# A change to a kernel

A Trainium2 kernel in raw Bass. Each change is traced through the code before it is run; then its result is given, and at the end why.

## The inputs

From the reference program:

~~~python
kernel_name = 'mk_prb_d1_jaxref_r4_ea4e85'
~~~

The reference program's inputs, by name, type and shape:

~~~text
L0_attn_x: float32 [16, 512, 256]
L0_attn_wq: float32 [256, 8, 128]
L0_attn_wk: float32 [256, 8, 128]
L0_attn_wv: float32 [256, 8, 128]
L0_attn_wo: float32 [8, 128, 256]
L0_ffn_k0: bool [512, 1024]
L0_ffn_k1: bool [1024, 1024]
L0_ffn_k2: bool [1024, 256]
L0_ffn_s0: float32 []
L0_ffn_s1: float32 []
L0_ffn_s2: float32 []
~~~

## The kernel

This version passes the check below. Parts that the changes do not touch are left out, as marked.

~~~python
from contextlib import ExitStack
import concourse.bass as bass
from concourse import mybir
F32 = mybir.dt.float32
F16 = mybir.dt.float16
I32 = mybir.dt.int32
U8 = mybir.dt.uint8
F8 = mybir.dt.float8e5
ALU = mybir.AluOpType
ACT = mybir.ActivationFunctionType
AX = mybir.AxisListType
NB = 16
T = 512
M = 256
H = 8
G = NB * H
EPS = 1e-5
HI, LO = 0, 1
WIDTH = [128 * (i + 1) for i in range(4)]
S_OFF = {3: 0, 2: 512, 0: 896, 1: 1024}
S_FILLS = [(3,), (2, 0), (1,)]
SQUARE = {3: (0, 0, 4), 2: (0, 1, 4), 1: (1, 0, 2), 0: (1, 1, 2)}
SQ_AT = [0, 2048]
SQ_SIZE = [1024, 512]
PV_RUNS = [(0, 0, 2, 4), (1, 0, 2, 4), (2, 0, 2, 4), (3, 0, 3, 4), (0, 1, 0, 2), (1, 1, 1, 2)]
ORING = 8
TRING = 3
FIRST = 2
LAST = ((-1, range(0, 5)), (0, range(5, 7)), (1, range(7, 8)))
DELAY = dict(hi=0, lo=10, swap=2, straight=8, crossed=8, qhi=22, qhi_w=11, qlo=32, bias=0, exp=10, exp_i=0,
             inv=22, high=24, high_i=5, low=38, low_i=3, turned=42, x_hi=40, x_lo=50, x_turned=61)
class Queue:
    def __init__(self, sem):
        self.items, self.sem, self.count, self.seen = [], sem, 0, {}
    def wait(self, *events):
        for sem, value in events:
            if self.seen.get(id(sem), 0) < value:
                self.seen[id(sem)] = value
                self.items.append(lambda e, s=sem, v=value: e.wait_ge(s, v))
    def put(self, make, signal=True):
        if not signal:
            self.items.append(make)
            return None
        self.count += 1
        self.items.append(lambda e: make(e).then_inc(self.sem, 1))
        return (self.sem, self.count)
    def dma(self, make, sem, value):
        self.items.append(lambda e: make(e).then_inc(sem, 16))
        return (sem, value)
    def play(self, e):
        for item in self.items:
            item(e)
def block_kernel(nc, x, wq, wk, wv, wo, k0, k1, k2, s3, cosT, sinT, out):
    ctx = ExitStack()
    with ctx:
        def sb(name, shape, dt=F32):
            return ctx.enter_context(nc.sbuf_tensor(name, shape, dt))
        def sem(name):
            return ctx.enter_context(nc.semaphore(name))
        W = {n: sb("w" + n, [128, 2, 2048], F16) for n in "qkvo"}
        W0 = sb("w0", [128, 2, 1024], F8)
        W1 = sb("w1", [128, 8, 1024], F16)
        W2 = sb("w2", [128, 8, 256], F8)
        COS = sb("cos", [128, T])
        SIN = sb("sin", [128, T])
        MASK = sb("mask", [128, T])
        ID = sb("ident", [128, 128])
        X = sb("xnat", [128, 2, 4, M])
        XP = sb("xp", [128, 2, 4, M], F16)
        XT = sb("xT", [128, 2, 2, 4, 2, 128], F16)
        QK = sb("qk", [128, 2, 4, T], F16)
        TA = sb("ta", [128, TRING, T])
        TB = sb("tb", [128, TRING, T])
        V = sb("v", [128, 2, 4, 1024], F16)
        O = sb("o", [128, ORING, 2, T], F16)
        P = sb("p", [128, 2, 1280])
        PH = sb("ph", [128, 2, 3072], F16)
        PT = sb("pt", [128, 24, 128], F16)
        H0 = sb("h0", [128, 2, 8, T], F16)
        H1 = sb("h1", [128, 2, 8, T], F16)
        BN = sb("bn", [128, 2, 4, 6])
        MV = sb("mv", [128, 2, 4, 2])
        VE = sb("ve", [128, 2, 4])
        RS = sb("rs", [128, 2, 4])
        HALF = sb("half", [128, 4])
        LESS = sb("less", [128, 1])
        MX = sb("mx", [128, 4, 4])
        NM = sb("nm", [128, 4, 4])
        SM = sb("sm", [128, 4, 4])
        RI = sb("ri", [128, 4, 4])
        RK = sb("rk", [128, 4, 4])
        S3 = sb("s3", [128, 3])
        DG = sb("dg", [128, 4])
        AR = sb("ar", [128, 4])
        P2 = sb("p2", [128, 4])
        KN = sb("kn", [128, 4])
        SG = sb("sg", [128, 8])
        SC = sb("sc", [128, 8])
        AM = P[:, 1, 0:256].rearrange("p (i n) -> p i n", i=2)
        ONES = P[:, 1, 256:384]
        BANK = [ctx.enter_context(nc.psum_tensor(f"bank{i}", [128, 512], F32)) for i in range(8)]
        def xn(b):
            if b == 0:
                return XP[:].rearrange("p s t m -> p (s t m)").bitcast(F32).rearrange("p (t m) -> p t m", t=4)
            return XT[:, b % 2].rearrange("p s t c n -> p (s t c n)").bitcast(F32).rearrange("p (t m) -> p t m", t=4)
        stage = {
            "q": V[:, 0].rearrange("p a b -> p (a b)").bitcast(F32),
# ... lines 108 to 116 left out
        sp = Queue(None)
# ... lines 118 to 120 left out
        s_xt = sem("s_xt")
        s_x = [sem("s_x0"), sem("s_x1")]
        s_first = sem("s_first")
        s_pt = sem("s_pt")
        s_out = [[sem(f"s_out{i}{f}") for f in range(2)] for i in range(2)]
        done = {}
        def x_load(b):
            if b >= 2:
                for f in range(2):
                    sp.wait(done["out", b - 2, f])
            src = x[b].rearrange("(t p) m -> p t m", p=128)
            done["x", b] = sp.dma(lambda e: e.dma_start(X[:, b % 2], src), s_x[b % 2], 16 * (b // 2 + 1))
        def w_load(n, src):
            done["w_in", n] = sp.dma(lambda e: e.dma_start(stage3[n] if n != "o" else stage[n].rearrange("p (h m) -> p h m", h=H), src),
                                     s_w[n], 16)
        def k_load(i, dst, src):
            done["k_in", i] = sp.dma(lambda e: e.dma_start(
                dst.bitcast(I32).rearrange("p (c n) -> p c n", c=src.shape[0] // 128),
                src.rearrange("(c p) n -> p c n", p=128)), s_k[i], 16)
        first = x[0].rearrange("(t p) m -> p t m", p=128)
# ... lines 141 to 152 left out
        def last_load():
            sp.wait(done["k0_diff", 0], done["k0_diff", 1])
            w_load("o", wo.rearrange("h d m -> d h m"))
# ... lines 156 to 202 left out
        def largest(i, n):
            dve.wait(done["w_in", n], done["am_zero"])
            done["largest", i] = dve.put(lambda e: e.tensor_reduce(AM[:, i // 2, i % 2:i % 2 + 1], stage3[n], AX.XY, ALU.max,
                                                                   apply_absolute_value=True))
        def turn_largest(i):
            pe.wait(done["largest", i], done["largest", i + 1], done["am_zero"], done["ident"])
            f = Fill(("am", i))
            f.mm((0, 128), AM[:, i // 2], ID[:], True, True)
            f.end([("am_max", i)])
            dve.wait(done[f.key])
            done["am_max", i] = dve.put(lambda e: e.tensor_reduce(AR[:, i:i + 1], f.ps[:, 0:128], AX.X, ALU.max))
        def powers(i, least):
# ... lines 215 to 220 left out
            a = dve.put(lambda e: e.tensor_scalar(DG[:, i:i + 2], ID[:, 0:2], AR[:, i + 1:i + 2], 2.0 ** -6,
                                                  ALU.mult, ALU.mult))
            pe.wait(a, done["ones"])
            f = Fill(("p2", i))
            f.mm((0, 2), ONES, DG[:, i:i + 2], True, True)
            f.end([("KN", i)])
            dve.wait(done[f.key])
            a = dve.put(lambda e: e.tensor_scalar(P2[:, i:i + 2], f.ps[:, 0:2], 1.0, None, ALU.mult))
            dve.wait(a)
            done["KN", i] = dve.put(lambda e: e.reciprocal(KN[:, i:i + 2], P2[:, i:i + 2]))
        def split_w(n, i, part, parts):
            c = 1 if n == "o" else 2
            w = 2048 // c // parts
            src = stage3[n][:, :, part * w:part * w + w]
            dst = [W[n][:, s, :].rearrange("p (c n) -> p c n", c=c)[:, :, part * w:part * w + w] for s in (HI, LO)]
            act.wait(done["KN", i - i % 2], done["w_in", n])
            hi = act.put(lambda e: e.activation(dst[HI], src, ACT.Copy, scale=KN[:, i:i + 1]))
            dve.wait(hi)
            done["W", n, part] = dve.put(lambda e: e.scalar_tensor_tensor(
                dst[LO], src, KN[:, i:i + 1], dst[HI], ALU.mult, ALU.subtract))
# ... lines 241 to 255 left out
        def halves(v, half):
            return v.rearrange("p (c n) -> p c n", c=2)[:, :, half * 512:half * 512 + 512]
# ... lines 258 to 266 left out
        def convert_k1(q, first, last):
            q.wait(done["k1_signs"], done["k_in", 1])
            for n in range(first, last):
                src = K1S[:, n * 1024:(n + 1) * 1024]
                if q is pool:
                    done["W1", n] = q.put(lambda e, n=n, src=src: e.tensor_scalar(
                        W1[:, n, :], src, SG[:, 3:4], SG[:, 4:5], ALU.mult, ALU.add))
                else:
                    done["W1", n] = q.put(lambda e, n=n, src=src: e.activation(
                        W1[:, n, :], src, ACT.Identity, scale=SG[:, 3:4], bias=SG[:, 4:5]))
        def convert_k2():
            act.wait(done["k_in", 2], done["less"])
            done["W2"] = act.put(lambda e: e.activation(
                W2[:].rearrange("p c n -> p (c n)"), K2S[:, 0:2048], ACT.Identity, scale=2.0, bias=LESS[:],
                saturate=False))
        fills = [0]
        users = [[] for _ in range(8)]
        clock = [0.0]
        later = []
        def at(delay, fn):
            later.append((clock[0] + delay, fn))
            later.sort(key=lambda item: item[0])
        def run_due():
            while later and later[0][0] <= clock[0]:
                later.pop(0)[1]()
        def need(key):
            while key not in done:
                later.pop(0)[1]()
            return done[key]
        class Fill:
            def __init__(self, key):
                self.bank = fills[0] % 8
                fills[0] += 1
                self.ps = BANK[self.bank]
                for k in users[self.bank]:
                    pe.wait(need(k))
                self.key, self.todo = key, []
            def mm(self, cols, lhsT, rhs, start, stop):
                self.todo.append(lambda e: e.matmul(self.ps[:, cols[0]:cols[1]], lhsT, rhs, start=start, stop=stop))
                clock[0] += max(cols[1] - cols[0], 128) / 512
            def turn(self, cols, src):
                self.todo.append(lambda e: e.transpose(self.ps[:, cols[0]:cols[1]], src, ID[:]))
                clock[0] += 0.4
            def wait(self, *events):
                self.todo.append(events)
            def begin(self, count=None):
                for make in self.todo[:count]:
                    if isinstance(make, tuple):
                        pe.wait(*make)
                    else:
                        pe.put(make, signal=False)
                self.todo = self.todo[count:] if count else []
            def end(self, read_by):
                self.begin(-1)
                done[self.key] = pe.put(self.todo[-1])
                users[self.bank] = read_by
            def group(self, cols, pairs):
                for n, (l, r) in enumerate(pairs):
                    self.mm(cols, l, r, n == 0, n == len(pairs) - 1)
        def split(f, hi_out, lo_out, hi_key, lo_key, scale=1.0, relu=False, free=(), cols=(0, 512)):
            src = f.ps[:, cols[0]:cols[1]]
            if len(hi_out.shape) == 3:
                src = src.rearrange("p (t n) -> p t n", n=hi_out.shape[2])
            def hi():
                act.wait(done[f.key], *[need(k) for k in free])
                func = ACT.Relu if relu else ACT.Copy
                done[hi_key] = act.put(lambda e: e.activation(hi_out, src, func, scale=scale))
            def lo():
                dve.wait(done[hi_key])
                if relu:
                    done[lo_key] = dve.put(lambda e: e.scalar_tensor_tensor(lo_out, src, 0.0, hi_out, ALU.max,
                                                                            ALU.subtract))
                else:
                    done[lo_key] = dve.put(lambda e: e.scalar_tensor_tensor(lo_out, src, scale, hi_out, ALU.mult,
                                                                            ALU.subtract))
            at(DELAY["hi"], hi)
            at(DELAY["lo"], lo)
        def three(a, b):
            return [(a(HI), b(HI)), (a(HI), b(LO)), (a(LO), b(HI))]
        def first_T():
            pe.wait(done["ident"])
            fs = [Fill(("T", c)) for c in range(2)]
            for t in range(4):
                pe.wait(done["xn", 0, t])
                for c, f in enumerate(fs):
                    f.turn((t * 128, t * 128 + 128), xn(0)[:, t, c * 128:c * 128 + 128])
                    if t < 3:
                        f.begin()
                    else:
                        f.end([("xT", 0, c)])
            for c, f in enumerate(fs):
                split(f, XT[:, 0, HI, :, c, :], XT[:, 0, LO, :, c, :], ("xT_hi", c), ("xT", 0, c))
        def norm_T(b):
            def hi():
                act.wait(done["xn", b])
                act.wait(done["xT", b - 1, 0] if b >= 2 else done["T", 1])
                done["xp", b, HI] = act.put(lambda e: e.activation(XP[:, HI], xn(b), ACT.Copy))
            def lo():
                dve.wait(done["xp", b, HI])
                done["xp", b, LO] = dve.put(lambda e: e.tensor_tensor(XP[:, LO], xn(b), XP[:, HI], ALU.subtract))
            def turned():
                sp.wait(done["xp", b, LO])
                done["xT", b, 0] = done["xT", b, 1] = sp.dma(lambda e: e.dma_start_transpose(
                    XT[:, b % 2].rearrange("p s t c n -> p (s t c) n"), XP[:].rearrange("p s t m -> p (s t m)")),
                    s_xt, 16 * b)
            at(DELAY["x_hi"], hi)
            at(DELAY["x_lo"], lo)
# ... lines 374 to 410 left out
            def lo_part():
                dve.wait(need(("qk_hi", n)))
                done["qk_lo", n] = dve.put(lambda e: e.tensor_tensor(lo, ta, hi, ALU.subtract))
# ... lines 414 to 418 left out
        def scores(g):
# ... lines 420 to 445 left out
            def bias():
                dve.wait(need(("max", g, 1)))
                done["bias", g] = dve.put(lambda e: e.tensor_scalar(NM[:, g % 4, :], MX[:, g % 4, :], SC[:, 1:2], None,
                                                                    ALU.mult))
            def exp_of(i):
                act.wait(need(("bias", g)))
                v = P[:, r, S_OFF[i]:S_OFF[i] + WIDTH[i]]
                done["exp", g, i] = act.put(lambda e: e.activation(
                    v, v, ACT.Exp, bias=NM[:, g % 4, i:i + 1], scale=SC[:, 0:1], accum_out=SM[:, g % 4, i:i + 1]))
# ... lines 455 to 460 left out
            def high(i):
                pool.wait(need(("inv_k", g)))
                if g < 2:
                    pool.wait(done["W", "v", 0], done["W", "v", 1])
                if g >= 2:
                    pool.wait(need(("pt", g - 2)))
                v = P[:, r, S_OFF[i]:S_OFF[i] + WIDTH[i]]
                done["P_hi", g, i] = pool.put(lambda e: e.tensor_scalar(
                    part(r, i, HI), v, RI[:, g % 4, i:i + 1], 4096.0, ALU.mult, ALU.mult))
            def low(i):
                dve.wait(need(("P_hi", g, i)))
                v = P[:, r, S_OFF[i]:S_OFF[i] + WIDTH[i]]
                done["P_lo", g, i] = dve.put(lambda e: e.scalar_tensor_tensor(
                    part(r, i, LO), v, RK[:, g % 4, i:i + 1], part(r, i, HI), ALU.mult, ALU.subtract))
            def turned():
                sp.wait(need(("P_lo", g, 0)), done["pad"])
                if g:
                    sp.wait(done["PV", g - 1])
                else:
                    sp.wait(done["W2"])
                for q in range(2):
                    a, n = SQ_AT[q], 2 * SQ_SIZE[q]
                    done["pt", g] = sp.dma(lambda e, a=a, n=n: e.dma_start_transpose(
                        PT[:, a // 128:(a + n) // 128, :], PH[:, r, a:a + n]), s_pt, 32 * (g + 1))
            at(DELAY["bias"], bias)
            at(DELAY["inv"], inverse)
            for n, i in enumerate((3, 2, 1, 0)):
                at(DELAY["exp"] + n * DELAY["exp_i"], lambda i=i: exp_of(i))
                at(DELAY["high"] + n * DELAY["high_i"], lambda i=i: high(i))
                at(DELAY["low"] + n * DELAY["low_i"], lambda i=i: low(i))
            if g:
                turns[g] = turned
            else:
                at(DELAY["turned"], turned)
        turns = {}
        def part(r, i, s):
            q, row, n = SQUARE[i]
            a = SQ_AT[q] + s * SQ_SIZE[q] + row * n * 128
            return PH[:, r, a:a + WIDTH[i]]
        def staged(s):
            if s < 4:
                return [("W1", k) for k in range(8)]
            return [("W", "o", p) for p in range(2)]
        def values(g):
            b, h = divmod(g, H)
            pe.wait(need(("pt", g)))
            pe.wait(*[need(("vp", b, h // 4, t, LO)) for t in range(4)])
            f = Fill(("PV", g))
            for n, (j, q, i0, i1) in enumerate(PV_RUNS):
                keys = 4 if q == 0 else 2
                base = SQ_AT[q] // 128
                def turned(s):
                    at_ = [base + s * SQ_SIZE[q] // 128 + SQUARE[i][1] * keys + j for i in range(i0, i1)]
                    if len(at_) == 1:
                        return PT[:, at_[0], :]
                    return PT[:, at_[0]:(at_[1] - 1 if at_[1] else None):-keys, :]
                for m, (l, v) in enumerate(three(lambda s: V[:, s, j, h * 128:h * 128 + 128], turned)):
                    f.mm((128 * i0, 128 * i1), l, v, n == 0 and m == 0, n == 5 and m == 2)
            s = g % ORING
            f.end([("o", g, LO)])
            free = [("proj", (g - ORING) // H, 1)] if g >= ORING else staged(s)
# ... lines 522 to 524 left out
        def v_proj(b, grp, t):
            pe.wait(need(("W", "v", grp)), need(("xT", b, 0)), need(("xT", b, 1)))
            f = Fill(("v", b, grp, t))
            pairs = []
            for c in range(2):
                pairs += three(lambda s: XT[:, b % 2, s, t, c, :],
                               lambda s: W["v"][:, s, c * 1024 + grp * 512:c * 1024 + grp * 512 + 512])
            f.group((0, 512), pairs)
            f.end([("vp", b, grp, t, LO)])
            free = [("PV", 8 * (b - 1) + 4 * grp + 3)] if b else [("W", n, p) for n in "qk" for p in range(4)]
            split(f, V[:, HI, t, grp * 512:grp * 512 + 512], V[:, LO, t, grp * 512:grp * 512 + 512],
                  ("vp", b, grp, t, HI), ("vp", b, grp, t, LO), scale=2.0 ** -6, free=free)
        def layer0(b, n):
            pe.wait(done["W0", n // 4])
            f = Fill(("l0", b, n))
            for c in range(2):
                f.wait(need(("xT", b, c)))
                for s in (HI, LO):
                    f.mm((0, 512), W0[:, c, n * 128:n * 128 + 128], XT[:, b % 2, s, :, c, :], c + s == 0, c + s == 2)
            f.end([("h0", b, n, LO)])
            free = [("l1", b - 1, 7)] if b else []
            split(f, H0[:, HI, n, :], H0[:, LO, n, :], ("h0", b, n, HI), ("h0", b, n, LO), relu=True, free=free)
        def layer1(b, n):
            f = Fill(("l1", b, n))
            for k in range(8):
                f.wait(done["W1", k], need(("h0", b, k, LO)))
                for s in (HI, LO):
                    f.mm((0, 512), W1[:, k, n * 128:n * 128 + 128], H0[:, s, k, :], k + s == 0, k + s == 8)
            f.end([("h1", b, n, LO)])
            free = [("l2", b - 1, 1)] if b else []
            split(f, H1[:, HI, n, :], H1[:, LO, n, :], ("h1", b, n, HI), ("h1", b, n, LO), relu=True, free=free)
        def layer2(b, u):
            pe.wait(done["W2"], *[need(("h1", b, k, LO)) for k in range(8)])
            f = Fill(("l2", b, u))
            for t in range(2):
                q = (2 * u + t) * 128
                f.group((256 * t, 256 * t + 256), [(H1[:, s, k, q:q + 128], W2[:, k, :]) for k in range(8)
                                                   for s in (HI, LO)])
            f.end([("ffn", b, u)])
            v = X[:, b % 2, 2 * u:2 * u + 2, :].rearrange("p t m -> p (t m)")
            def add():
                dve.wait(done[f.key], done["ffn_scale"])
                done["ffn", b, u] = dve.put(lambda e: e.scalar_tensor_tensor(v, f.ps[:, :], FS, v, ALU.mult, ALU.add))
            at(0, add)
        def proj_mm(f, b, q, cols, heads):
            for h in heads:
                s = (8 * b + h) % ORING
                f.wait(need(("o", 8 * b + h, LO)))
                for n, (l, r) in enumerate(three(lambda part: O[:, s, part, q * 128:q * 128 + 128],
                                                 lambda part: W["o"][:, part, h * 256:h * 256 + 256])):
                    f.mm(cols, l, r, h == 0 and n == 0, h == H - 1 and n == 2)
        def finish(f, b, q, width, key):
            n = width // 256
            v = X[:, b % 2, q:q + n, :].rearrange("p t m -> p (t m)")
            dve.wait(done[f.key], need(("ffn", b, q // 2)), done["attn_scale"])
            done[key] = dve.put(lambda e: e.scalar_tensor_tensor(v, f.ps[:, 0:width], AS, v, ALU.mult, ALU.add))
        def send(b, u):
# ... lines 582 to 612 left out
        FS, AS = SC[:, 5:6], SC[:, 6:7]
        fillers = {}
        def add_filler(slot, order, job):
            fillers.setdefault(slot, []).append((order, job))
        for b in range(NB):
            z = 8 * b
            last = b == NB - 1
            if b:
                for n in range(8):
                    add_filler((z if b > 1 else 4) - 2 + n // 4, n % 4, lambda n=n, b=b: layer0(b, n))
                for t, (slot, order) in enumerate(((-2, 4), (0, 0), (0, 2), (0, 3))):
                    add_filler(z + slot, order, lambda b=b, t=t: v_proj(b, 0, t))
            else:
                for t in range(4):
                    add_filler(0, 4, lambda t=t: v_proj(0, 0, t))
            for n, slot in enumerate((0, 2, 2, 3, 4, 4, 5, 5)):
                if last:
                    slot = (0, 1, 2, 3, 4, 5, 5, 6)[n]
                elif b == 0:
                    if n < FIRST:
                        continue
                    slot = (-2, -2, -2, -2, -1, 0, 1, 1)[n]
                elif b == 1:
                    slot = (-3, -3, -2, -1, -1, 3, 4, 5)[n]
                add_filler(z + slot, 1 if n < 5 else 3, lambda b=b, n=n: layer1(b, n))
            for t, (slot, order) in enumerate(((3, 0), (3, 2), (3, 3), (4, 2))):
                add_filler(z + slot, order, lambda b=b, t=t: v_proj(b, 1, t))
            for k in range(2):
                add_filler(z + (7 if last else 6 + k if b else 2 + 2 * k), 5, lambda b=b, k=k: layer2(b, k))
        for slot, heads in LAST:
            add_filler(G + slot, 4, lambda heads=heads: proj_last(heads))
        def normal(b):
            norm(b)
            at(20, lambda: norm_apply(b))
            norm_T(b)
# ... lines 648 to 660 left out
        sign_k0(1)
        pool.wait(done["xn", 0])
        convert_k1(pool, 0, 5)
        convert_k1(act, 5, 8)
        largest(0, "q")
        largest(1, "k")
        for n in range(8):
            layer0(0, n)
# ... lines 669 to 677 left out
        done["scale"] = dve.put(lambda e: e.tensor_scalar(SC[:, 1:2], SC[:, 0:1], -1.0, None, ALU.mult))
        layer1(0, 1)
        run_due()
        for g in range(-2, G + 2):
# ... lines 682 to 693 left out
                normal(1)
            if g == -2:
                convert_k2()
                at(3, lambda: largest(2, "v"))
                at(9, lambda: largest(3, "o"))
            if g == -1:
                split_w("q", 0, 1, 4)
                split_w("k", 1, 1, 4)
                for p in (2, 3):
                    at(3 + 12 * (p - 2), lambda p=p: split_w("q", 0, p, 4))
                    at(3 + 12 * (p - 2), lambda p=p: split_w("k", 1, p, 4))
            if g == 0:
                at(30, lambda: split_w("o", 3, 0, 2))
            if g == 2:
                split_w("o", 3, 1, 2)
                done["attn_scale"] = dve.put(lambda e: e.tensor_scalar(SC[:, 6:7], P2[:, 2:3], P2[:, 3:4], None,
# ... lines 710 to 740 left out
        block = ctx.enter_context(nc.Block())
        @block.sync
        def _(e):
            sp.play(e)
        @block.gpsimd
        def _(e):
            pool.play(e)
        @block.scalar
        def _(e):
            act.play(e)
        @block.vector
        def _(e):
            dve.play(e)
        @block.tensor
        def _(e):
            pe.play(e)
def kernel(L0_attn_x, L0_attn_wq, L0_attn_wk, L0_attn_wv, L0_attn_wo, L0_ffn_k0, L0_ffn_k1, L0_ffn_k2,
# ... lines 758 to 774 left out
    for name, a in arrays.items():
        a = np.ascontiguousarray(a)
        maps["in_" + name] = a
        args.append(nc.dram_tensor("in_" + name, a.shape, mybir.dt.from_np(a.dtype), kind="ExternalInput").ap())
    args.append(nc.dram_tensor("out_0", (NB, T, M), F32, kind="ExternalOutput").ap())
# ... lines 780 to 783 left out
~~~

## The check

Each version is built for the chip and then run in the instruction-level simulator with its race detector on. The run must end, and the outputs must be finite and agree with the reference within bounds. A version can fail by a data race, a semaphore race, a deadlock, NaN or inf, wrong values, a read of memory that it has not written, or a refusal by the build. The simulator fills memory that was never written with NaN and refuses most reads of bytes that still belong to an earlier tile. The race detector takes semaphore waits and drains, with what follows from them, as order. Queue order serves between TensorE's matmuls and transposes, except in the row-tile case below; on another engine it does not order a compute instruction's write after an earlier compute instruction's read, whatever the distance. It also counts as data races, when nothing orders them, two engines on one PSUM bank and 32-partition quadrant, reads included; two matmuls from different row tiles of one tiling mode into one bank and quadrant; and two Pool instructions in which different Q7 cores both read or both write the same 16 partitions, the cores being counted from each operand's start partition. A wait on an engine's compute instruction covers its earlier compute instructions. Most reads of SBUF or PSUM bytes last written under another tensor's name are refused, padding included.

## Change 1, to the kernel above

~~~diff
--- before.py
+++ after.py
@@ -25,10 +25,16 @@
 PV_RUNS = [(0, 0, 2, 4), (1, 0, 2, 4), (2, 0, 2, 4), (3, 0, 3, 4), (0, 1, 0, 2), (1, 1, 1, 2)]
 ORING = 8
 TRING = 3
+PRODUCTS = {1: (0, 2), 2: (1, 0), 3: (6, 1), 4: (2, 6), 5: (3, 3), 6: (4, 5), 7: (5, 4)}
+V_FIRST = ((-3, 4), (-2, 4), (-1, 4), (0, 0))
+V_REST = ((-1, 4), (-1, 4), (0, 0), (0, 2))
+S_FIRST = ((-3, 1), (-2, 1), (-1, 1), (0, 1), (2, 1), (4, 3), (5, 1), (5, 3))
+S_REST = ((0, 5), (2, 1), (2, 3), (3, 5), (4, 3), (4, 5), (5, 1), (5, 3))
+S_LAST = ((0, 5), (2, 3), (3, 5), (4, 3), (4, 5), (5, 3), (6, 1), (6, 3))
 FIRST = 2
 LAST = ((-1, range(0, 5)), (0, range(5, 7)), (1, range(7, 8)))
 DELAY = dict(hi=0, lo=10, swap=2, straight=8, crossed=8, qhi=22, qhi_w=11, qlo=32, bias=0, exp=10, exp_i=0,
-             inv=22, high=24, high_i=5, low=38, low_i=3, turned=42, x_hi=40, x_lo=50, x_turned=61)
+             differ=4, keep_hi=5, keep_lo=10, t_hi=20, t_lo=26, add=3, inv=22, high=24, high_i=5, low=38, low_i=3, turned=42, x_hi=40, x_lo=50, x_turned=61)
 class Queue:
     def __init__(self, sem):
         self.items, self.sem, self.count, self.seen = [], sem, 0, {}
@@ -59,14 +65,14 @@
             return ctx.enter_context(nc.semaphore(name))
         W = {n: sb("w" + n, [128, 2, 2048], F16) for n in "qkvo"}
         W0 = sb("w0", [128, 2, 1024], F8)
-        W1 = sb("w1", [128, 8, 1024], F16)
+        WA = sb("wa", [128, 7, 4, 512], F8)
         W2 = sb("w2", [128, 8, 256], F8)
         COS = sb("cos", [128, T])
         SIN = sb("sin", [128, T])
         MASK = sb("mask", [128, T])
         ID = sb("ident", [128, 128])
         X = sb("xnat", [128, 2, 4, M])
-        XP = sb("xp", [128, 2, 4, M], F16)
+        RT = sb("rt", [128, 8, 256])
         XT = sb("xT", [128, 2, 2, 4, 2, 128], F16)
         QK = sb("qk", [128, 2, 4, T], F16)
         TA = sb("ta", [128, TRING, T])
@@ -76,7 +82,7 @@
         P = sb("p", [128, 2, 1280])
         PH = sb("ph", [128, 2, 3072], F16)
         PT = sb("pt", [128, 24, 128], F16)
-        H0 = sb("h0", [128, 2, 8, T], F16)
+        HB = sb("hb", [128, 7, 2, 4, 256], F16)
         H1 = sb("h1", [128, 2, 8, T], F16)
         BN = sb("bn", [128, 2, 4, 6])
         MV = sb("mv", [128, 2, 4, 2])
@@ -96,12 +102,21 @@
         KN = sb("kn", [128, 4])
         SG = sb("sg", [128, 8])
         SC = sb("sc", [128, 8])
+        XP = RT[:, 0:4].rearrange("p a b -> p (a b)").bitcast(F16).rearrange("p (s t m) -> p s t m", s=2, t=4)
+        S5 = RT[:, 6:8].rearrange("p a b -> p (a b)")
+        PTS = [PT[:], RT[:, 0:6].rearrange("p a b -> p (a b)").bitcast(F16).rearrange("p (a b) -> p a b", a=24)]
+        flat = HB[:].rearrange("p a b c d -> p (a b c d)")
+        H0 = flat[:, 0:8192].rearrange("p (s k n) -> p s k n", s=2, k=8)
+        W1F = [flat[:, 8192:14336].rearrange("p (k n) -> p k n", k=6),
+               RT[:, 4:8].rearrange("p a b -> p (a b)").bitcast(F16).rearrange("p (k n) -> p k n", k=2)]
+        def w1(k, n=1):
+            return W1F[0][:, k:k + n, :] if k < 6 else W1F[1][:, k - 6:k - 6 + n, :]
         AM = P[:, 1, 0:256].rearrange("p (i n) -> p i n", i=2)
         ONES = P[:, 1, 256:384]
         BANK = [ctx.enter_context(nc.psum_tensor(f"bank{i}", [128, 512], F32)) for i in range(8)]
         def xn(b):
             if b == 0:
-                return XP[:].rearrange("p s t m -> p (s t m)").bitcast(F32).rearrange("p (t m) -> p t m", t=4)
+                return RT[:, 0:4]
             return XT[:, b % 2].rearrange("p s t c n -> p (s t c n)").bitcast(F32).rearrange("p (t m) -> p t m", t=4)
         stage = {
             "q": V[:, 0].rearrange("p a b -> p (a b)").bitcast(F32),
@@ -207,7 +222,7 @@
         def turn_largest(i):
             pe.wait(done["largest", i], done["largest", i + 1], done["am_zero"], done["ident"])
             f = Fill(("am", i))
-            f.mm((0, 128), AM[:, i // 2], ID[:], True, True)
+            f.mm((0, 128), AM[:, i // 2], ID[:])
             f.end([("am_max", i)])
             dve.wait(done[f.key])
             done["am_max", i] = dve.put(lambda e: e.tensor_reduce(AR[:, i:i + 1], f.ps[:, 0:128], AX.X, ALU.max))
@@ -222,7 +237,7 @@
                                                   ALU.mult, ALU.mult))
             pe.wait(a, done["ones"])
             f = Fill(("p2", i))
-            f.mm((0, 2), ONES, DG[:, i:i + 2], True, True)
+            f.mm((0, 2), ONES, DG[:, i:i + 2])
             f.end([("KN", i)])
             dve.wait(done[f.key])
             a = dve.put(lambda e: e.tensor_scalar(P2[:, i:i + 2], f.ps[:, 0:2], 1.0, None, ALU.mult))
@@ -270,16 +285,34 @@
                 src = K1S[:, n * 1024:(n + 1) * 1024]
                 if q is pool:
                     done["W1", n] = q.put(lambda e, n=n, src=src: e.tensor_scalar(
-                        W1[:, n, :], src, SG[:, 3:4], SG[:, 4:5], ALU.mult, ALU.add))
+                        w1(n)[:, 0], src, SG[:, 3:4], SG[:, 4:5], ALU.mult, ALU.add))
                 else:
                     done["W1", n] = q.put(lambda e, n=n, src=src: e.activation(
-                        W1[:, n, :], src, ACT.Identity, scale=SG[:, 3:4], bias=SG[:, 4:5]))
+                        w1(n)[:, 0], src, ACT.Identity, scale=SG[:, 3:4], bias=SG[:, 4:5]))
+        def block(i):
+            for k in (0, 2):
+                src = w1(4 * (i > 0) + k, 2)[:, :, 512 * (i == 2):512 * (i == 2) + 512]
+                act.wait(*[done["W1", 4 * (i > 0) + k + d] for d in range(2)])
+                done["WA", i] = act.put(lambda e, k=k, src=src: e.activation(
+                    WA[:, i, k:k + 2, :], src, ACT.Copy, saturate=False))
+        def combine(i):
+            for k in (0, 2):
+                a11, a21 = w1(k, 2)[:, :, 0:512], w1(k, 2)[:, :, 512:1024]
+                a12, a22 = w1(4 + k, 2)[:, :, 0:512], w1(4 + k, 2)[:, :, 512:1024]
+                a, b, op = {3: (a21, a22, ALU.add), 4: (WA[:, 3, k:k + 2, :], a11, ALU.subtract),
+                            5: (a11, a21, ALU.subtract), 6: (a12, WA[:, 4, k:k + 2, :], ALU.subtract)}[i]
+                pool.wait(*[done["W1", n] for n in range(8)])
+                if i in (4, 6):
+                    pool.wait(done["WA", {4: 3, 6: 4}[i]])
+                done["WA", i] = pool.put(lambda e, k=k, a=a, b=b, op=op: e.tensor_tensor(
+                    WA[:, i, k:k + 2, :], a, b, op, saturate=False))
         def convert_k2():
             act.wait(done["k_in", 2], done["less"])
             done["W2"] = act.put(lambda e: e.activation(
                 W2[:].rearrange("p c n -> p (c n)"), K2S[:, 0:2048], ACT.Identity, scale=2.0, bias=LESS[:],
                 saturate=False))
-        fills = [0]
+        banks = list(range(8))
+        filled = [False] * 8
         users = [[] for _ in range(8)]
         clock = [0.0]
         later = []
@@ -294,18 +327,27 @@
                 later.pop(0)[1]()
             return done[key]
         class Fill:
-            def __init__(self, key):
-                self.bank = fills[0] % 8
-                fills[0] += 1
+            def __init__(self, key, seeded=False, hold=False):
+                self.bank = next(i for i in banks if filled[i] or not seeded)
+                banks.remove(self.bank)
+                self.hold = hold
+                if not hold:
+                    banks.append(self.bank)
                 self.ps = BANK[self.bank]
-                for k in users[self.bank]:
-                    pe.wait(need(k))
+                self.free_by = users[self.bank]
+                if not seeded:
+                    for k in self.free_by:
+                        pe.wait(need(k))
+                self.first, self.columns, self.seeded = not seeded, 0, seeded
                 self.key, self.todo = key, []
-            def mm(self, cols, lhsT, rhs, start, stop):
-                self.todo.append(lambda e: e.matmul(self.ps[:, cols[0]:cols[1]], lhsT, rhs, start=start, stop=stop))
+            def mm(self, cols, lhsT, rhs, skip=False):
+                first, self.first = self.first, False
+                self.columns = max(self.columns, cols[1])
+                self.todo.append(lambda e, stop=False: e.matmul(
+                    self.ps[:, cols[0]:cols[1]], lhsT, rhs, start=first, stop=stop, skip_group_check=skip))
                 clock[0] += max(cols[1] - cols[0], 128) / 512
             def turn(self, cols, src):
-                self.todo.append(lambda e: e.transpose(self.ps[:, cols[0]:cols[1]], src, ID[:]))
+                self.todo.append(lambda e, stop=False: e.transpose(self.ps[:, cols[0]:cols[1]], src, ID[:]))
                 clock[0] += 0.4
             def wait(self, *events):
                 self.todo.append(events)
@@ -316,19 +358,26 @@
                     else:
                         pe.put(make, signal=False)
                 self.todo = self.todo[count:] if count else []
+            def mark(self, key):
+                self.begin(-1)
+                last, self.todo = self.todo[-1], []
+                done[key] = pe.put(lambda e: last(e, True))
             def end(self, read_by):
-                self.begin(-1)
-                done[self.key] = pe.put(self.todo[-1])
+                self.mark(self.key)
                 users[self.bank] = read_by
+                filled[self.bank] = self.seeded or self.columns == 512
+                if self.hold:
+                    banks.append(self.bank)
             def group(self, cols, pairs):
-                for n, (l, r) in enumerate(pairs):
-                    self.mm(cols, l, r, n == 0, n == len(pairs) - 1)
-        def split(f, hi_out, lo_out, hi_key, lo_key, scale=1.0, relu=False, free=(), cols=(0, 512)):
+                for l, r in pairs:
+                    self.mm(cols, l, r)
+        def split(f, hi_out, lo_out, hi_key, lo_key, scale=1.0, relu=False, free=(), cols=(0, 512), after=None,
+                  late=0):
             src = f.ps[:, cols[0]:cols[1]]
             if len(hi_out.shape) == 3:
                 src = src.rearrange("p (t n) -> p t n", n=hi_out.shape[2])
             def hi():
-                act.wait(done[f.key], *[need(k) for k in free])
+                act.wait(done[after or f.key], *[need(k) for k in free])
                 func = ACT.Relu if relu else ACT.Copy
                 done[hi_key] = act.put(lambda e: e.activation(hi_out, src, func, scale=scale))
             def lo():
@@ -339,8 +388,8 @@
                 else:
                     done[lo_key] = dve.put(lambda e: e.scalar_tensor_tensor(lo_out, src, scale, hi_out, ALU.mult,
                                                                             ALU.subtract))
-            at(DELAY["hi"], hi)
-            at(DELAY["lo"], lo)
+            at(DELAY["hi"] + late, hi)
+            at(DELAY["lo"] + late, lo)
         def three(a, b):
             return [(a(HI), b(HI)), (a(HI), b(LO)), (a(LO), b(HI))]
         def first_T():
@@ -367,7 +416,7 @@
             def turned():
                 sp.wait(done["xp", b, LO])
                 done["xT", b, 0] = done["xT", b, 1] = sp.dma(lambda e: e.dma_start_transpose(
-                    XT[:, b % 2].rearrange("p s t c n -> p (s t c) n"), XP[:].rearrange("p s t m -> p (s t m)")),
+                    XT[:, b % 2].rearrange("p s t c n -> p (s t c) n"), XP.rearrange("p s t m -> p (s t m)")),
                     s_xt, 16 * b)
             at(DELAY["x_hi"], hi)
             at(DELAY["x_lo"], lo)
@@ -472,27 +521,32 @@
                 v = P[:, r, S_OFF[i]:S_OFF[i] + WIDTH[i]]
                 done["P_lo", g, i] = dve.put(lambda e: e.scalar_tensor_tensor(
                     part(r, i, LO), v, RK[:, g % 4, i:i + 1], part(r, i, HI), ALU.mult, ALU.subtract))
+            home = turned_home(g)
             def turned():
-                sp.wait(need(("P_lo", g, 0)), done["pad"])
-                if g:
-                    sp.wait(done["PV", g - 1])
-                else:
-                    sp.wait(done["W2"])
+                sp.wait(need(("P_lo", g, 0)), done["pad"], done["W2"])
+                if home in held_by:
+                    sp.wait(done["PV", held_by[home]])
+                if home:
+                    sp.wait(done["h0t", NB - 1, 3], done["h0r", NB - 1, 3])
+                held_by[home] = g
                 for q in range(2):
                     a, n = SQ_AT[q], 2 * SQ_SIZE[q]
                     done["pt", g] = sp.dma(lambda e, a=a, n=n: e.dma_start_transpose(
-                        PT[:, a // 128:(a + n) // 128, :], PH[:, r, a:a + n]), s_pt, 32 * (g + 1))
+                        PTS[home][:, a // 128:(a + n) // 128, :], PH[:, r, a:a + n]), s_pt, 32 * (g + 1))
             at(DELAY["bias"], bias)
             at(DELAY["inv"], inverse)
             for n, i in enumerate((3, 2, 1, 0)):
                 at(DELAY["exp"] + n * DELAY["exp_i"], lambda i=i: exp_of(i))
                 at(DELAY["high"] + n * DELAY["high_i"], lambda i=i: high(i))
                 at(DELAY["low"] + n * DELAY["low_i"], lambda i=i: low(i))
-            if g:
+            if 0 < g < G - 5:
                 turns[g] = turned
             else:
                 at(DELAY["turned"], turned)
         turns = {}
+        held_by = {}
+        def turned_home(g):
+            return g % 2 if g >= G - 6 else 0
         def part(r, i, s):
             q, row, n = SQUARE[i]
             a = SQ_AT[q] + s * SQ_SIZE[q] + row * n * 128
@@ -506,16 +560,16 @@
             pe.wait(need(("pt", g)))
             pe.wait(*[need(("vp", b, h // 4, t, LO)) for t in range(4)])
             f = Fill(("PV", g))
-            for n, (j, q, i0, i1) in enumerate(PV_RUNS):
+            for j, q, i0, i1 in PV_RUNS:
                 keys = 4 if q == 0 else 2
                 base = SQ_AT[q] // 128
                 def turned(s):
                     at_ = [base + s * SQ_SIZE[q] // 128 + SQUARE[i][1] * keys + j for i in range(i0, i1)]
                     if len(at_) == 1:
-                        return PT[:, at_[0], :]
-                    return PT[:, at_[0]:(at_[1] - 1 if at_[1] else None):-keys, :]
-                for m, (l, v) in enumerate(three(lambda s: V[:, s, j, h * 128:h * 128 + 128], turned)):
-                    f.mm((128 * i0, 128 * i1), l, v, n == 0 and m == 0, n == 5 and m == 2)
+                        return PTS[turned_home(g)][:, at_[0], :]
+                    return PTS[turned_home(g)][:, at_[0]:(at_[1] - 1 if at_[1] else None):-keys, :]
+                for l, v in three(lambda s: V[:, s, j, h * 128:h * 128 + 128], turned):
+                    f.mm((128 * i0, 128 * i1), l, v)
             s = g % ORING
             f.end([("o", g, LO)])
             free = [("proj", (g - ORING) // H, 1)] if g >= ORING else staged(s)
@@ -540,21 +594,143 @@
             for c in range(2):
                 f.wait(need(("xT", b, c)))
                 for s in (HI, LO):
-                    f.mm((0, 512), W0[:, c, n * 128:n * 128 + 128], XT[:, b % 2, s, :, c, :], c + s == 0, c + s == 2)
+                    f.mm((0, 512), W0[:, c, n * 128:n * 128 + 128], XT[:, b % 2, s, :, c, :])
             f.end([("h0", b, n, LO)])
-            free = [("l1", b - 1, 7)] if b else []
-            split(f, H0[:, HI, n, :], H0[:, LO, n, :], ("h0", b, n, HI), ("h0", b, n, LO), relu=True, free=free)
+            split(f, H0[:, HI, n, :], H0[:, LO, n, :], ("h0", b, n, HI), ("h0", b, n, LO), relu=True)
         def layer1(b, n):
             f = Fill(("l1", b, n))
             for k in range(8):
                 f.wait(done["W1", k], need(("h0", b, k, LO)))
                 for s in (HI, LO):
-                    f.mm((0, 512), W1[:, k, n * 128:n * 128 + 128], H0[:, s, k, :], k + s == 0, k + s == 8)
+                    f.mm((0, 512), w1(k)[:, 0, n * 128:n * 128 + 128], H0[:, s, k, :])
             f.end([("h1", b, n, LO)])
-            free = [("l2", b - 1, 1)] if b else []
-            split(f, H1[:, HI, n, :], H1[:, LO, n, :], ("h1", b, n, HI), ("h1", b, n, LO), relu=True, free=free)
+            split(f, H1[:, HI, n, :], H1[:, LO, n, :], ("h1", b, n, HI), ("h1", b, n, LO), relu=True)
+        def layer0_pair(b, i):
+            read = ("seg", b - 1, 1, 4) if b > 1 else ("l1", 0, 7)
+            for half in range(2):
+                n = i + 4 * half
+                f = Fill(("l0", b, n))
+                for c in range(2):
+                    f.wait(need(("xT", b, c)))
+                    for s in (HI, LO):
+                        f.mm((0, 512), W0[:, c, n * 128:n * 128 + 128], XT[:, b % 2, s, :, c, :])
+                f.end([("r", b, i, half)])
+                def keep(f=f, half=half):
+                    act.wait(done[f.key])
+                    if i:
+                        act.wait(need(("T", b, i - 1)), need(("h0r", b, i - 1)))
+                    done["r", b, i, half] = act.put(lambda e: e.activation(
+                        RT[:, 2 - 2 * half:4 - 2 * half].rearrange("p a b -> p (a b)"), f.ps[:, :], ACT.Relu))
+                at(0, keep)
+            def differences():
+                pool.wait(need(("r", b, i, 0)), need(("r", b, i, 1)))
+                if i:
+                    pool.wait(need(("h0t", b, i - 1)))
+                elif b > 1:
+                    pool.wait(need(("add", b - 1, 1, 7)))
+                else:
+                    pool.wait(done["l1", 0, 7], *[done["WA", n] for n in range(3)])
+                t1 = pool.put(lambda e: e.tensor_tensor(RT[:, 4], RT[:, 3], RT[:, 2], ALU.subtract))
+                pool.put(lambda e: e.tensor_tensor(RT[:, 5], RT[:, 1], RT[:, 3], ALU.subtract))
+                pool.wait(t1)
+                t2 = pool.put(lambda e: e.tensor_tensor(RT[:, 6], RT[:, 1], RT[:, 4], ALU.subtract))
+                pool.wait(t2)
+                done["T", b, i] = pool.put(lambda e: e.tensor_tensor(RT[:, 7], RT[:, 0], RT[:, 6], ALU.subtract))
+            def halves_of(first, last, key, after):
+                def hi():
+                    act.wait(*[need(k) for k in after], done[read])
+                    done[key + "_hi", b, i] = act.put(lambda e: e.activation(
+                        HB[:, first:last, HI, i, :], RT[:, first + (first > 0):last + (first > 0)], ACT.Copy))
+                def lo():
+                    dve.wait(need((key + "_hi", b, i)))
+                    done[key, b, i] = dve.put(lambda e: e.tensor_tensor(
+                        HB[:, first:last, LO, i, :], RT[:, first + (first > 0):last + (first > 0)],
+                        HB[:, first:last, HI, i, :], ALU.subtract))
+                return hi, lo
+            hi, lo = halves_of(0, 3, "h0r", [("r", b, i, 0), ("r", b, i, 1)])
+            t_hi, t_lo = halves_of(3, 7, "h0t", [("T", b, i)])
+            at(DELAY["differ"], differences)
+            at(DELAY["keep_hi"], hi)
+            at(DELAY["keep_lo"], lo)
+            at(DELAY["t_hi"], t_hi)
+            at(DELAY["t_lo"], t_lo)
+        seg = {}
+        def product(f, b, j, p):
+            w, h = PRODUCTS[p]
+            pe.wait(done["WA", w])
+            for u in range(2):
+                for k in range(4):
+                    f.wait(need(("h0r" if h < 3 else "h0t", b, k)))
+                    for s in (HI, LO):
+                        f.mm((256 * u, 256 * u + 256), WA[:, w, k, (2 * j + u) * 128:(2 * j + u) * 128 + 128],
+                             HB[:, h, s, k, :], skip=True)
+        def copy(src, dst, key, after):
+            def run():
+                act.wait(done[after], *[need(k) for k in dst.free_by])
+                done[key] = act.put(lambda e: e.activation(dst.ps[:, :], src.ps[:, :], ACT.Copy))
+            at(0, run)
+        def kept(f, b, j, half, tokens, **more):
+            n = 4 * half + 2 * j
+            split(f, H1[:, HI, n:n + 2, 256 * tokens:256 * tokens + 256],
+                  H1[:, LO, n:n + 2, 256 * tokens:256 * tokens + 256], ("h1", b, j, half, tokens, HI),
+                  ("h1", b, j, half, tokens, LO), relu=True, free=[("l2", b - 1, tokens)], **more)
+        def add_p5(f, b, j, p, after):
+            def run():
+                dve.wait(*[need(k) for k in after], need(("s5", b, j)))
+                done["add", b, j, p] = dve.put(lambda e: e.tensor_tensor(f.ps[:, :], f.ps[:, :], S5, ALU.add))
+            at(DELAY["add"], run)
+        def strassen(b, j, part):
+            def lo_key(half, tokens):
+                return [("h1", b, j, half, tokens, LO)]
+            if part == 0:
+                top = seg["top"] = Fill(("seg", b, j, 3), hold=True)
+                product(top, b, j, 1)
+                top.mark(("seg", b, j, 1))
+                seg["c11"] = Fill(("seg", b, j, 2), seeded=True, hold=True)
+                copy(top, seg["c11"], ("copy", b, j, 1), ("seg", b, j, 1))
+                f = Fill(("seg", b, j, 5))
+                product(f, b, j, 5)
+                f.end([("s5", b, j)])
+                def keep():
+                    act.wait(done[f.key])
+                    before = ("add", b - (j == 0), 1 - j, 7)
+                    if before[1] >= 1:
+                        act.wait(need(before))
+                    done["s5", b, j] = act.put(lambda e: e.activation(S5, f.ps[:, :], ACT.Copy))
+                at(0, keep)
+            elif part == 1:
+                top = seg["top"]
+                pe.wait(need(("copy", b, j, 1)))
+                product(top, b, j, 6)
+                top.mark(("seg", b, j, 6))
+                seg["c22"] = Fill(("seg", b, j, 7), seeded=True, hold=True)
+                copy(top, seg["c22"], ("copy", b, j, 2), ("seg", b, j, 6))
+                product(seg["c11"], b, j, 2)
+                seg["c11"].end(lo_key(0, 0))
+                kept(seg["c11"], b, j, 0, 0)
+            elif part == 2:
+                low, top = seg["c22"], seg["top"]
+                pe.wait(need(("copy", b, j, 2)))
+                product(low, b, j, 7)
+                low.end(lo_key(1, 1))
+                seg["c21"] = Fill(("seg", b, j, 4), seeded=True, hold=True)
+                copy(low, seg["c21"], ("copy", b, j, 3), ("seg", b, j, 7))
+                add_p5(low, b, j, 7, [("copy", b, j, 3)])
+                kept(low, b, j, 1, 1, after=("add", b, j, 7), late=DELAY["add"] + 2)
+                product(top, b, j, 3)
+                top.end(lo_key(0, 1))
+                add_p5(top, b, j, 3, [("seg", b, j, 3)])
+                kept(top, b, j, 0, 1, after=("add", b, j, 3), late=DELAY["add"] + 2)
+            else:
+                pe.wait(need(("copy", b, j, 3)))
+                product(seg["c21"], b, j, 4)
+                seg["c21"].end(lo_key(1, 0))
+                kept(seg["c21"], b, j, 1, 0)
         def layer2(b, u):
-            pe.wait(done["W2"], *[need(("h1", b, k, LO)) for k in range(8)])
+            if b:
+                pe.wait(*[need(("h1", b, j, half, u, LO)) for j in range(2) for half in range(2)])
+            else:
+                pe.wait(done["W2"], *[need(("h1", b, k, LO)) for k in range(8)])
             f = Fill(("l2", b, u))
             for t in range(2):
                 q = (2 * u + t) * 128
@@ -570,9 +746,9 @@
             for h in heads:
                 s = (8 * b + h) % ORING
                 f.wait(need(("o", 8 * b + h, LO)))
-                for n, (l, r) in enumerate(three(lambda part: O[:, s, part, q * 128:q * 128 + 128],
-                                                 lambda part: W["o"][:, part, h * 256:h * 256 + 256])):
-                    f.mm(cols, l, r, h == 0 and n == 0, h == H - 1 and n == 2)
+                for l, r in three(lambda part: O[:, s, part, q * 128:q * 128 + 128],
+                                  lambda part: W["o"][:, part, h * 256:h * 256 + 256]):
+                    f.mm(cols, l, r)
         def finish(f, b, q, width, key):
             n = width // 256
             v = X[:, b % 2, q:q + n, :].rearrange("p t m -> p (t m)")
@@ -618,23 +794,18 @@
             z = 8 * b
             last = b == NB - 1
             if b:
-                for n in range(8):
-                    add_filler((z if b > 1 else 4) - 2 + n // 4, n % 4, lambda n=n, b=b: layer0(b, n))
-                for t, (slot, order) in enumerate(((-2, 4), (0, 0), (0, 2), (0, 3))):
+                for i in range(4):
+                    add_filler((z if b > 1 else 4) - 2 + i // 2, i % 2, lambda i=i, b=b: layer0_pair(b, i))
+                for t, (slot, order) in enumerate(V_FIRST if b == 1 else V_REST):
                     add_filler(z + slot, order, lambda b=b, t=t: v_proj(b, 0, t))
+                for n, (slot, order) in enumerate(S_FIRST if b == 1 else S_LAST if last else S_REST):
+                    add_filler(z + slot, order, lambda b=b, n=n: strassen(b, n // 4, n % 4))
             else:
                 for t in range(4):
                     add_filler(0, 4, lambda t=t: v_proj(0, 0, t))
-            for n, slot in enumerate((0, 2, 2, 3, 4, 4, 5, 5)):
-                if last:
-                    slot = (0, 1, 2, 3, 4, 5, 5, 6)[n]
-                elif b == 0:
-                    if n < FIRST:
-                        continue
-                    slot = (-2, -2, -2, -2, -1, 0, 1, 1)[n]
-                elif b == 1:
-                    slot = (-3, -3, -2, -1, -1, 3, 4, 5)[n]
-                add_filler(z + slot, 1 if n < 5 else 3, lambda b=b, n=n: layer1(b, n))
+                for n, slot in enumerate((-2, -2, -2, -2, -1, 0, 1, 1)):
+                    if n >= FIRST:
+                        add_filler(slot, 1 if n < 5 else 3, lambda n=n: layer1(0, n))
             for t, (slot, order) in enumerate(((3, 0), (3, 2), (3, 3), (4, 2))):
                 add_filler(z + slot, order, lambda b=b, t=t: v_proj(b, 1, t))
             for k in range(2):
@@ -662,6 +833,8 @@
         pool.wait(done["xn", 0])
         convert_k1(pool, 0, 5)
         convert_k1(act, 5, 8)
+        combine(3)
+        combine(4)
         largest(0, "q")
         largest(1, "k")
         for n in range(8):
@@ -694,15 +867,20 @@
                 normal(1)
             if g == -2:
                 convert_k2()
+                at(6, lambda: block(0))
+                at(8, lambda: block(1))
+                at(24, lambda: combine(5))
                 at(3, lambda: largest(2, "v"))
                 at(9, lambda: largest(3, "o"))
             if g == -1:
+                at(32, lambda: block(2))
                 split_w("q", 0, 1, 4)
                 split_w("k", 1, 1, 4)
                 for p in (2, 3):
                     at(3 + 12 * (p - 2), lambda p=p: split_w("q", 0, p, 4))
                     at(3 + 12 * (p - 2), lambda p=p: split_w("k", 1, p, 4))
             if g == 0:
+                at(16, lambda: combine(6))
                 at(30, lambda: split_w("o", 3, 0, 2))
             if g == 2:
                 split_w("o", 3, 1, 2)
~~~

### Trace

1. Hunks in order.
   - Constants: `PRODUCTS`, slot tables and new delays.
   - Buffers: `W1` (F16) becomes `WA` (F8, 7x4x512). `XP` becomes a view of `RT` (8x256 fp32). `H0` becomes a view of `HB` (14336 fp16). `S5` is `RT[6:8]`, `PTS[1]` is `RT[0:6]`, and `w1(k)` lies in `HB` 8192:14336 and `RT[4:8]`.
   - `mm` loses start/stop. `block` and `combine` write `WA`. `Fill` gains `seeded` and `hold`, plus a list of free banks; `mark` is new, and `split` gains `after` and `late`.
   - The score transposes get two homes, `PTS[0]` and `PTS[1]`, and their wait list changes. `turns` now takes only `0 < g < G - 5`.
   - `layer0_pair`, `product`, `copy`, `add_p5` and `strassen` are new; fillers and conversions are rescheduled.

2. Sizes. `HB` has 7·2·4·256 = 14336 elements; H0 takes 8192 and six w1 rows of 1024 take 6144, which is exact. `RT[4:8]` is 1024 fp32 = 2048 fp16 = two w1 rows. `PTS[1]` is 1536 fp32 = 3072 fp16 = 24x128. Per partition W1 and H0 release 16+16 KiB and XP 4 KiB; WA takes 14, HB 28 and RT 8 KiB. Growth is 14 KiB. The total cannot be formed with lines left out, though the listed tensors alone leave room to be judged only by the build.

3. Algebra. `keep` puts half 0 into `RT[2:4]` (B11, B12) and half 1 into `RT[0:2]` (B21, B22). Differences: RT4=B12-B11, RT5=B22-B12, RT6=B22-RT4, RT7=B21-RT6. `HB` 0..2 = B21, B22, B11; 3..6 = RT4..7. WA: 0=a11, 1=a12, 2=a22, 3=a21+a22, 4=WA3-a11, 5=a11-a21, 6=a12-WA4. Then C11=P1+P2, C12=P1+P6+P5+P3, C21=P1+P6+P7+P4 (RT7 carries the negated sign) and C22=P1+P6+P7+P5. This is Winograd's form and agrees with the code. If the converted signs are ±1, the entries 0, ±1, ±2, ±3, ±4 are exact in e5m2.

4. Can the seeds be lost? The Trainium skill's PSUM page states that ScalarE writes leave `has_written` alone and a matmul without `first_mm` adds only where the bit is set. `filled` is true only after a fill that reached column 512 or a seeded one. PV covers 256:512 and then 0:256; layer2 covers both halves, now with one start. (2,0) scores cover 384+128. A `turn` leaves `columns` at 0, so it counts as unfilled. Bits are set, so accumulation onto the copy holds for those printed fills; `proj_last` is left out.

5. Bank conflicts in `strassen`. Part 1 has `pe.wait(need(("copy", b, j, 1)))` before P6 enters `top`, and before `c11` is added to. Part 2 waits copy 2 before P7 and P3. Copy 3 reads `low`, and `add_p5(low...)` waits for it. `hold` keeps a bank out of `banks` until `end`. `dst.free_by` makes the copy wait for earlier readers. No pair is left open.

6. S5 reuse: `before = ("add", ..., 7)` names add 7, yet add 3 reads S5 later. Does anything cover it? `kept(top, ..., after=("add", b, j, 3))` puts a wait for add 3 on ScalarE before the next `keep`. For Pool's rewrite of RT6, `need(("r", b, i, 0))` is a ScalarE instruction after that one. Covered transitively.

7. HB over H0 and w1 for b=1: `done[read]` is `("l1", 0, 7)`, and Pool waits `WA` 0..2 before T, which `t_hi` awaits. For b>1, `("seg", b-1, 1, 4)` is the last product, at slot z-3, before `layer0_pair` at z-2. `RT[0:4]` for i>0 waits T and h0r. XP's rewrite by `norm_T` relies on `xn` from the left-out `norm_apply`; no guess is made.

8. Transposes at the tail. G=128. `turned_home` gives 122→0, 123→1, 124→0, 125→1, 126→0, 127→1. Overwriting `RT[0:6]` is guarded by `done["h0t", 15, 3]` and `done["h0r", 15, 3]`; S5 sits outside it. Data hazards on the two homes close through `held_by`.

9. Next, the semaphore. Every g still uses one `s_pt`: two DMAs, awaited value `32 * (g + 1)`. Before the change `sp.wait(done["PV", g - 1])` preceded g's DMAs, and PV g-1 had waited `pt` g-1, so every increment of g-1 had landed. Now g=125 waits `PV 123` only, and `P_lo 125`. Does either imply `pt` 124 complete? `high(125)` waits `pt 123`. `low(125)` waits `P_hi`. PV 123 waited `pt` 123, value 3968. DMAs of 124 started after PV 122 and P_lo 124, and may be in flight.

10. So 124 and 125 can be outstanding together. The PE wait in `values(124)` is `s_pt >= 4000`. The value after 123 is 3968. Each of the four DMAs adds 16 in engine-sized pieces. The DMA page warns that two DMAs in flight sharing one semaphore can fill each other's count, and that completion is not FIFO per issuing engine. Increments of 125 can therefore meet the wait meant for 124. The same holds for 123 beside 122: home 1 has no holder, so neither PV 121 nor PV 122 is named in its waits.

11. Could another chain order them? It would need DVE's `P_lo 125` to stand behind something that implies `pt` 124 complete, such as an instruction that depends on PV 124. The printed delays place low at 38–47 after `scores`, and the point of `held_by` is to issue before PV g-1. The main loop's exact placement is left out, so such a chain is not shown for all of 123..127.

12. Other semaphores: `s_xt` steps by one DMA per batch, unchanged. `saturate=False` on Pool `tensor_tensor` is a new argument; the Trainium skill does not say whether it is accepted. GpSimd touches only SBUF here.

13. Weighing: the arithmetic, seeds, banks and buffer reuse hold on the printed lines. The dropped `PV g-1` wait leaves `s_pt` shared by two unordered transposes in the last heads. The forecast is a semaphore race there, with the residual doubt being the unseen loop order.

Verdict before the run: it fails with a semaphore race (chance of passing: 36 in 100).

### Result

The version failed with a semaphore race.

~~~text
SemaphoreRace: SP (I-677) increments semaphore 118:s_pt from 3936 to 3952 and is not ordered after PE (I-25628)'s wait for it >= 3936, which can be met by SP (I-674) (incremented it to 3920), SP (I-675) (incremented it to 3936) and also by SP (I-675) (incremented it to 3936) and this update: on hardware the wait may pass after either.
~~~

## Trying a fix

Step 10 found it, in its 123-beside-122 case: PE (I-25628) waits 3936 = 32 * 123 for head 122; SP (I-674) and (I-675) supply it, and SP (I-677) is head 123's. Each home needs its own semaphore and count; restoring the PV wait would undo the overlap.

~~~diff
--- before.py
+++ after.py
@@ -138,4 +138,5 @@
         s_first = sem("s_first")
         s_pt = sem("s_pt")
+        s_pt1 = sem("s_pt1")
         s_out = [[sem(f"s_out{i}{f}") for f in range(2)] for i in range(2)]
         done = {}
@@ -530,8 +531,10 @@
                     sp.wait(done["h0t", NB - 1, 3], done["h0r", NB - 1, 3])
                 held_by[home] = g
+                rounds[home] += 1
                 for q in range(2):
                     a, n = SQ_AT[q], 2 * SQ_SIZE[q]
                     done["pt", g] = sp.dma(lambda e, a=a, n=n: e.dma_start_transpose(
-                        PTS[home][:, a // 128:(a + n) // 128, :], PH[:, r, a:a + n]), s_pt, 32 * (g + 1))
+                        PTS[home][:, a // 128:(a + n) // 128, :], PH[:, r, a:a + n]),
+                        (s_pt, s_pt1)[home], 32 * rounds[home])
             at(DELAY["bias"], bias)
             at(DELAY["inv"], inverse)
@@ -546,4 +549,5 @@
         turns = {}
         held_by = {}
+        rounds = [0, 0]
         def turned_home(g):
             return g % 2 if g >= G - 6 else 0
~~~

Within a home, the next transposes wait for the holder's PV, which follows PE's wait for that holder's full count, so later increments are ordered. Heads 124 and 126 now reach 3968 and 4000 on s_pt; 123, 125 and 127 reach 32, 64 and 96 on s_pt1. One more semaphore is used and no SBUF. The risks are a left-out line that uses the old count and a data race or wrong value that the stop hid. Chance of passing: 83 in 100.

The patched version passed the check.

The run confirms that separate semaphores and counts leave no race that the check reports; it was made in the simulator, not on a chip. The patch cures the fault: within a home, later increments follow PE's wait. The two homes, their overlap and the rest of the change are kept, and it gives up only one more semaphore. No other printed place needs the same mending.

## Why change 1 failed

The deciding rule is in the message, and the Trainium skill's DMA page agrees: a later DMA's early engine increments can fill an earlier one's count. Before the change, `sp.wait(done["PV", g - 1])` protected the shared counter, since each `PV` follows PE's wait for its own transposes. On a chip PE could read part of `PTS[0]` before it lands (not run).

The trace in hindsight. The forecast before the run was right. Step 10 decided it, in its closing case of 123 beside 122: "home 1 has no holder". The step's leading example, 124 with 125, is the same fault two heads later. Recounted, 32·124 = 3968 and 32·125 = 4000, as the trace has them, and growth is 50 − 36 = 14 KiB. Step 11 left open a hidden ordering chain through unprinted loop lines; the result settles that none exists for 122 and 123. Steps 4 and 7 left `proj_last` and `norm_apply` open, as their lines are not printed; the patched version passes without touching those parts.

To carry over. When a second destination buffer lets the next DMA start before the previous one's consumer, check whether both still count on one semaphore and whether the dropped wait was what separated their increments from the consumer's wait.
